# A change to a kernel

A Trainium2 kernel in raw Bass. Each change is traced through the code before it is run; then its result is given, and at the end why.

## The inputs

The reference program's inputs, by name, type and shape:

~~~text
x: float32 [2, 512, 144]
cond_1152: float32 [2, 144]
L0_cond_W_qkv: float32 [144, 432]
L0_cond_b_qkv: float32 [432]
L0_cond_W_proj: float32 [144, 144]
L0_cond_b_proj: float32 [144]
L0_cond_W_fc1: float32 [144, 576]
L0_cond_b_fc1: float32 [576]
L0_cond_W_fc2: float32 [576, 144]
L0_cond_b_fc2: float32 [144]
L0_cond_W_ada: float32 [144, 864]
L0_cond_b_ada: float32 [864]
L1_cond_Wq: float32 [144, 144]
L1_cond_Wk: float32 [144, 144]
L1_cond_Wv: float32 [144, 144]
L1_cond_Wp: float32 [144, 144]
L1_cond_bp: float32 [144]
L1_cond_W1: float32 [144, 576]
L1_cond_b1: float32 [576]
L1_cond_W2: float32 [576, 144]
L1_cond_b2: float32 [144]
L1_cond_Wa: float32 [144, 864]
L1_cond_ba: float32 [864]
~~~

## The kernel

This version passes the check below. Parts that the changes do not touch are left out, as marked.

~~~python
import concourse.bass as bass
import concourse.mybir as mybir
from contextlib import ExitStack
F32 = mybir.dt.float32
F32R = mybir.dt.float32r
BF16 = mybir.dt.bfloat16
U32 = mybir.dt.uint32
ALU = mybir.AluOpType
ACT = mybir.ActivationFunctionType
AX = mybir.AxisListType
P = 128
B, T, C = 2, 512, 144
L = 2
H = 16
D = C // H
FF = 4 * C
NT = T // P
R = C - P
NG = 4
HG = H // NG
QK = 2 * C
QKW = [128, 128, QK - 256]
FW = [128, 128, 128, 128, FF - 512]
NF = len(FW)
VW = D + 1
CT = 32
SR = 96
EPS = 1e-6
SCALE = float(D) ** -0.5
NEG = -1e30
GELU_C = 0.7978845608028654
GELU_A = 0.044715
Q_RUNS = [(0, 1, 3), (1, 1, 2), (2, 1, 1)]
K_RUNS = [(0, 3, 1), (0, 2, 1), (0, 1, 1)]
PRODUCTS = 6
MROW = PRODUCTS * D
KROWS = 96
SH, SC, GA = 0, 1, 2
def head_items(l, b):
    return ([("stats", l, b, 0), ("norm", l, b, 0), ("hT", l, b, 0, 1), ("hT", l, b, 0, 0)]
            + [("qk", l, b, c) for c in (2, 0, 1)] + [("v", l, b, i) for i in range(2)])
def tail_items(l, b):
    items = [("aT", l, b, 0), ("aT", l, b, 1), ("proj", l, b, 0), ("proj", l, b, 1),
             ("stats", l, b, 1), ("norm", l, b, 1), ("hT", l, b, 1, 1), ("hT", l, b, 1, 0)]
    for c in range(NF + 2):
        if c < NF:
            items.append(("fc1", l, b, c))
        if c >= 1 and c - 1 < NF:
            items.append(("tanh", l, b, c - 1))
        if c >= 2:
            items.append(("gate", l, b, c - 2))
    return items + [("fc2", l, b, 0), ("fc2", l, b, 1)]
SIDE = ([("acol", 0, 0), ("wsplit", 0, 0)] + head_items(0, 0) + head_items(0, 1)
        + tail_items(0, 0) + head_items(1, 0) + tail_items(0, 1) + head_items(1, 1)
        + tail_items(1, 0) + tail_items(1, 1))
WEIGHTS = ([("acol", 0, 1), ("wsplit", 0, 1), ("wsplit", 1, 0), ("wsplit", 1, 1), ("acol", 1, 0), ("acol", 1, 1)]
           + [("agate", l, b) for l in range(L) for b in range(B)])
GROUPS = L * B * NG
BANKS = 7
def keys_of(l, qt):
    return (qt + 1) * P if l else T
def first_query(l, kt):
    return kt * P if l else 0
def steps():
    out = []
    def add(stream, engine, item, ns, *after):
        out.append((stream, engine, item, ns, after))
    cost = {"acol": (800, 350), "agate": (1150, 370), "v": (1000, 370), "proj": (1150, 370), "fc2": (2900, 370)}
    loaded = {("acol", 0, 0): 5500, ("acol", 0, 1): 10000, ("wsplit", 0, 0): 7500, ("wsplit", 0, 1): 12000,
              ("wsplit", 1, 0): 14000, ("wsplit", 1, 1): 16000, ("acol", 1, 0): 18000, ("agate", 0, 0): 9000,
              ("agate", 1, 0): 18000}
    norm = None
    for item in SIDE + WEIGHTS:
        kind, l, *rest = item
        b = rest[0]
        stream = "side" if item in SIDE else "weights"
        if kind in cost:
            after = {"acol": [], "agate": [],
                     "v": [("DVE", ("hT", l, b, 0, 0))],
                     "proj": [("ACT", ("aT", l, b, 0)), ("ACT", ("aT", l, b, 1)), ("POOL", ("agate", l, b))],
                     "fc2": [("DVE", ("gate", l, b, NF - 1))]}[kind]
            add(stream, "PE", item, cost[kind][0], *after, loaded.get(item, 0))
            add(stream, "DVE", item, cost[kind][1], ("PE", item))
            if kind == "agate":
                add(stream, "POOL", item, 3200, ("DVE", item), 66000)
            if kind == "fc2" and l == L - 1:
                add("side", "SP", item, 500, ("DVE", item))
        elif kind == "wsplit":
            add(stream, "ACT", item, 1700, loaded[item])
            if stream == "side":
                add(stream, "DVE", item, 1100, ("ACT", item))
            else:
                add(stream, "POOL", item, 6500 if b else 3500, ("ACT", item), 25000)
        elif kind == "stats":
            k = rest[1]
            last = ("proj", l, b) if k else ("fc2", l - 1, b)
            add("side", "DVE", item, 1500, *([("DVE", (*last, i)) for i in range(2)] if l or k else []))
            add("side", "POOL", item, 960, ("DVE", item))
        elif kind == "norm":
            after = [("POOL", ("stats", *item[1:]))]
            if norm:
                after += [("PE", ("hT", *norm[1:], r)) for r in range(2)]
            norm = item
            add("side", "DVE", item, 1060, *after)
        elif kind == "hT":
            k, r = rest[1:]
            add("side", "PE", item, 250 if r else 850, ("DVE", ("norm", l, b, k)))
            add("side", "ACT", item, 660, ("PE", item), ("DVE", ("acol", l, k)))
            add("side", "DVE", item, 1350 if r else 1050, ("ACT", item))
        elif kind == "qk":
            add("side", "PE", item, 860, ("DVE", ("hT", l, b, 0, 0)), ("POOL", ("wsplit", l, 0)) if l else ("DVE", ("wsplit", 0, 0)))
            add("side", "ACT", item, 480, ("PE", item))
            add("side", "DVE", item, 1700, ("ACT", item))
            c = rest[1]
            after = [("PE", ("scores", (b + 1) * NG - 1, 15))] if l and c < 2 else []
            add("side", "SP", item, (4500, 6000, 900)[c], ("DVE", item), *after)
        elif kind == "aT":
            add("side", "PE", item, 250 if rest[1] else 450, ("DVE", ("o", (l * B + b + 1) * NG - 1)))
            add("side", "ACT", item, 480, ("PE", item))
        elif kind == "fc1":
            c = rest[1]
            mlp = [("DVE", ("gate", *((l, 0) if b else (l - 1, 1)), c))] if l or b else [("POOL", ("wsplit", 1, 1)), ("PE", ("agate", 1, B - 1))]
            add("side", "PE", item, 860, ("DVE", ("hT", l, b, 1, 0)), ("POOL", ("wsplit", l, 1)))
            add("side", "ACT", item, 960, ("PE", item), *mlp)
            if l == 0:
                add("side", "DVE", item, 1000, ("ACT", item))
        elif kind == "tanh" and l == 0:
            add("side", "ACT", item, 520, ("DVE", ("fc1", *item[1:])))
        elif kind == "gate":
            add("side", "DVE", item, 620, ("ACT", ("fc1" if l else "tanh", *item[1:])))
    for g in range(GROUPS):
        l, b = g // (B * NG), g // NG % B
        for u in range(HG * NT):
            w = keys_of(l, u % NT)
            add("max", "PE", ("max", g, u), w / 2.4 + 60 * l, ("SP", ("qk", l, b, 1)))
            add("max", "DVE", ("max", g, u), w / 0.96 + 65, ("PE", ("max", g, u)),
                *([("POOL", ("msplit", g - 2))] if g >= 2 else []))
# ... lines 138 to 155 left out
READER = {"hT": "ACT", "qk": "DVE", "fc1": "ACT", "aT": "ACT", "mT": "ACT", "scores": "ACT"}
ENGINES = ("PE", "ACT", "DVE", "POOL", "SP")
HOLD = {"attend": 3, "max": 3}
OTHERS, CALM = 2, 5
HANDOVER = 150
WINDOW = 0
def plan():
    queues, cost, after, behind, inf = {}, {}, {}, {}, float("inf")
    for stream, engine, item, ns, follows in steps():
# ... lines 165 to 171 left out
    def chain_from(step):
        stack = [step]
        while stack:
            top = stack[-1]
            open_ones = [x for x in behind.get(top, []) if x not in urgency]
            if open_ones:
                stack.extend(open_ones)
            else:
                urgency[top] = cost[top] + HANDOVER * 0 + max([urgency[x] for x in behind.get(top, [])], default=0)
                stack.pop()
# ... lines 182 to 186 left out
    done, order = {}, {engine: [] for engine in ENGINES}
    bank, before, holder = {}, {}, [(None, None)] * BANKS
# ... lines 189 to 235 left out
        start, _, engine, stream, item, k = best
# ... lines 237 to 245 left out
ORDER, BANK, BEFORE = plan()
def ordinals(kinds):
    return {item: n for n, item in enumerate((item for item in SIDE if item[0] in kinds), 1)}
def two_block_kernel(nc, a, out):
    ctx = ExitStack()
    def sb(name, shape, dt=F32):
        return ctx.enter_context(nc.sbuf_tensor(name, shape, dt))
    def ps(name, shape):
        return ctx.enter_context(nc.psum_tensor(name, shape, F32))
    def sem(name):
        return ctx.enter_context(nc.semaphore(name))
    with ctx:
# ... lines 258 to 261 left out
        onesb = sb("onesb", [P, T], BF16)
        zerosb = sb("zerosb", [P, T], BF16)
# ... lines 264 to 274 left out
        cond = sb("cond", [P, 4, B])
        cond_r = sb("cond_r", [R + 1, 4, B])
        cond_w = sb("cond_w", [P, B, P])
        cond_wr = sb("cond_wr", [R + 1, B, P])
        mod = [sb(f"mod{l}", [P, 2, 2, B]) for l in range(L)]
        mod_r = [sb(f"mod_r{l}", [R, 2, 2, B]) for l in range(L)]
        X = [sb(f"X{b}", [P, NT, C]) for b in range(B)]
# ... lines 282 to 291 left out
        parts = sb("parts", [P, 3, 3, T], BF16)
        rest = sb("rest", [P, T])
        QS = [sb(f"QS{b}", [P, H, T], BF16) for b in range(B)]
        KS = [sb(f"KS{b}", [P, H, T], BF16) for b in range(B)]
        gates = [[sb(f"gates{l}{b}", [P, 2, C]) for b in range(B)] for l in range(L)]
        V = [sb(f"V{b}", [P, NT, H, VW]) for b in range(B)]
# ... lines 298 to 302 left out
        OT = sb("OT", [P, T])
# ... lines 304 to 306 left out
        aT_r = sb("aT_r", [SR, T])
        xh = sb("xh", [P, NF, T])
        U = sb("U", [P, NF, T])
# ... lines 310 to 318 left out
        PB = [ps(f"PB{k}", [P, T]) for k in range(BANKS)]
        OB = ps("OB", [P, T])
        def bank_of(item):
            return PB[BANK[item]][:, :]
        scratch = nc.dram_tensor("qk_parts", [L, B, 2, 3, D, H, T], BF16, kind="Internal").ap()
# ... lines 324 to 329 left out
        rows_zero = sem("rows_zero")
        filled_first = sem("filled_first")
        filled = sem("filled")
        q_zeroed = [sem(f"q_zeroed{b}") for b in range(B)]
        k_zeroed = [sem(f"k_zeroed{b}") for b in range(B)]
# ... lines 335 to 339 left out
        silu_ready = sem("silu_ready")
        high_w = sem("high_w")
        low_w = [sem(f"low_w{l}{k}") for l in range(L) for k in range(2)]
        wide_ready = sem("wide_ready")
        split = sem("split")
        gw_filled = sem("gw_filled")
        gated = sem("gated")
        outputs_filled = sem("outputs_filled")
        stats_ready = sem("stats_ready")
        rstd_ready = sem("rstd_ready")
        normed = sem("normed")
        bank_full = [sem(f"bank_full{k}") for k in range(BANKS)]
        bank_free = [sem(f"bank_free{k}") for k in range(BANKS)]
        high_ready = sem("high_ready")
        parts_ready = sem("parts_ready")
        parts_out = sem("parts_out")
        stacked = [[sem(f"stacked{p}{i}") for i in range(2)] for p in range(L * B)]
        msplit_ready = sem("msplit_ready")
        m_in = [sem(f"m_in{i}") for i in range(2)]
        pv_done = sem("pv_done")
        o_ready = sem("o_ready")
        u_ready = sem("u_ready")
        t_ready = sem("t_ready")
        g_ready = sem("g_ready")
        stored = sem("stored")
# ... lines 365 to 368 left out
        STATS = ordinals(("stats",))
        NORM = ordinals(("norm",))
        QKN = ordinals(("qk",))
        GATE = ordinals(("gate",))
        HTN = ordinals(("hT",))
        GELU_U = {i: n for n, i in enumerate((i for i in SIDE if i[0] == "fc1" and i[1] == 0), 1)}
        NSTACK = len(Q_RUNS) + len(K_RUNS)
        def full(eng, item):
            eng.wait_ge(bank_full[BANK[item]], nth[item])
        def released(eng, item):
            eng.wait_ge(bank_free[BANK[item]], nth[item])
        def attended(eng, g, kt):
            eng.wait_ge(pv_done, g * NT + kt + 1)
        def before(l, b):
            return (l, 0) if b else (l - 1, 1)
        def lb(g):
            return g // (B * NG), g // NG % B, g % NG * HG
        def by_part(w):
            v = w.rearrange("p (s h d) -> p s d h", s=2, h=H)
            return v[:, :, 0:D - 1, :], v[:, :, D - 1, :]
        def in_part(w):
            return (w[:, 0:2 * P].rearrange("p (s d h) -> p s d h", s=2, h=H),
                    w[:, 2 * P:QK].rearrange("p (s h) -> p s h", s=2))
        def pieces(l, k):
            n = R + 1
            if k:
                s, r = w_fc1_s[l], raw_r[l][1]
                return [(raw[l][1], w_fc1[l][0][:, :], w_fc1[l][1][:, :]), (r, s[0:n, :], s[64:64 + n, :])]
            s, r = w_qkv_s[l], raw_r[l][0]
            out = [*zip(by_part(raw[l][0]), in_part(w_qk[l][0][:, :]), in_part(w_qk[l][1][:, :]))]
            out += [*zip(by_part(r[:, 0:QK]), in_part(s[0:n, 0:QK]), in_part(s[64:64 + n, 0:QK]))]
            return out + [(r[:, QK:], s[0:n, QK:], s[64:64 + n, QK:])]
        def low_values(eng, l, k, link):
            for n, (whole, high, low) in enumerate(pieces(l, k), 1):
                ins = eng.tensor_tensor(low, whole, high.bitcast(F32), ALU.subtract)
                if n < len(pieces(l, k)):
                    link(ins)
            return ins
        block = ctx.enter_context(nc.Block())
        @block.sync
        def _(sp):
            sp.dma_start(cond[:, 0, :], a["cond_1152"][0:P]).then_inc(cond_in, 16)
            sp.dma_start(cond_r[0:R, 0, :], a["cond_1152"][P:C]).then_inc(cond_in, 16)
            row = lambda v: v.rearrange("(a n) -> a n", a=1)
            ada = [("L0_cond_W_ada", "L0_cond_b_ada"), ("L1_cond_Wa", "L1_cond_ba")]
            qkv = [[("L0_cond_W_qkv", i * C) for i in range(3)], [("L1_cond_Wq", 0), ("L1_cond_Wk", 0), ("L1_cond_Wv", 0)]]
            def load_ada(l, k, n=1):
                w, bias = (a[name] for name in ada[l])
                cols = slice(k * 3 * C, (k + n) * 3 * C)
                sp.dma_start(w_ada[l][:, cols], w[0:P, cols]).then_inc(ada_in[l][k], 16)
                sp.dma_start(w_ada_r[l][0:R, cols], w[P:C, cols]).then_inc(ada_in[l][k], 16)
                sp.dma_start(w_ada_r[l][R:R + 1, cols], row(bias)[:, cols]).then_inc(ada_in[l][k], 16)
            def load_x(b):
                sp.dma_start(X[b][:, :, :], a["x"][b].rearrange("(t p) c -> p t c", p=P)).then_inc(x_in[b], 16)
# ... lines 423 to 435 left out
            def load_fc1(l):
                w1, b1 = (a[n] for n in names[l][2:4])
                sp.dma_start(raw[l][1], w1[0:P, :]).then_inc(fc1_in[l], 16)
                sp.dma_start(raw_r[l][1][0:R], w1[P:C, :]).then_inc(fc1_in[l], 16)
                sp.dma_start(raw_r[l][1][R:R + 1], row(b1)).then_inc(fc1_in[l], 16)
            def load_out(l):
                wp, bp, _, _, w2, b2 = (a[n] for n in names[l])
                sp.dma_start(w_proj[l][:, :], wp[0:P, :]).then_inc(proj_in[l], 16)
                sp.dma_start(w_proj_r[l][0:R], wp[P:C, :]).then_inc(proj_in[l], 16)
                sp.dma_start(w_proj_r[l][R:R + 1], row(bp)).then_inc(proj_in[l], 16)
                sp.dma_start(w_fc2[l][:, 0:4, :], w2[0:4 * P, :].rearrange("(c p) n -> p c n", p=P)).then_inc(proj_in[l], 16)
                sp.dma_start(w_fc2[l][0:FW[4], 4, :], w2[4 * P:FF, :]).then_inc(proj_in[l], 16)
                sp.dma_start(w_fc2[l][FW[4]:FW[4] + 1, 4, :], row(b2)).then_inc(proj_in[l], 16)
            def load_rest(part):
                if part == 0:
                    load_fc1(0)
                    for i, name in enumerate(("L1_cond_Wq", "L1_cond_Wk")):
                        sp.dma_start(raw[1][0][:, i * C:(i + 1) * C], a[name][0:P, :]).then_inc(qkv_in[1], 16)
                    for i, name in enumerate(("L1_cond_Wq", "L1_cond_Wk", "L1_cond_Wv")):
                        sp.dma_start(raw_r[1][0][0:R, i * C:(i + 1) * C], a[name][P:C, :]).then_inc(qkv_in[1], 16)
                    sp.dma_start(w_v[1][:, :], a["L1_cond_Wv"][0:P, :]).then_inc(qkv_in[1], 16)
                    load_fc1(1)
                    load_ada(1, 0, 2)
                else:
                    load_out(0)
                    load_out(1)
            load_rest(0)
            for item in ORDER["SP"]:
                kind, *args = item
                if kind == "qk":
                    l, b, c = args
                    sp.wait_ge(parts_ready, QKN[item])
                    if c == 2:
                        for i in range(2):
                            sp.dma_start(scratch[l, b, i, :, D - 1].rearrange("s h t -> h s t"),
                                         parts[i * H:(i + 1) * H, 2, :, :]).then_inc(parts_out, 16)
                        continue
                    sp.dma_start(scratch[l, b, c, :, 0:D - 1].rearrange("s d h t -> (d h) s t"),
                                 parts[:, c, :, :]).then_inc(parts_out, 16)
                    sp.wait_ge(parts_out, 64 * (l * B + b) + 48 + 16 * c)
                    if c == 0:
                        sp.wait_ge(rows_zero, 2)
                    if l:
                        full(sp, ("scores", (b + 1) * NG - 1, HG * NT - 1))
                    else:
                        sp.wait_ge((k_zeroed if c else q_zeroed)[b], 1)
                    dst, runs = (KS[b], K_RUNS) if c else (QS[b], Q_RUNS)
                    if l == 0 and c:
                        sp.dma_start(dst[MROW:MROW + 3, :, :],
                                     onesb[0:3, None, :].to_broadcast([3, H, T])).then_inc(stacked[b][0], 16)
                    for i, (h0, h1) in enumerate(((0, HG), (HG, H))):
                        done = stacked[l * B + b][i]
                        row0 = 0
                        for first, n, times in runs:
                            src = scratch[l, b, c, first:first + n, :, h0:h1, :]
                            if times > 1:
                                src = src.to_broadcast([times, D, h1 - h0, T])
                            rows = D * n * times
                            sp.dma_start(dst[row0:row0 + rows, h0:h1, :], src).then_inc(done, 16)
                            row0 += rows
                        if l and c == 0:
                            sp.dma_start(dst[MROW:MROW + 3, h0:h1, :],
                                         zerosb[0:3, None, :].to_broadcast([3, h1 - h0, T])).then_inc(done, 16)
                    if (l, b, c) == (0, 0, 1):
                        load_rest(1)
                elif kind == "fc2":
                    l, b, i = args
                    released(sp, item)
                    sp.dma_start(out[b, 2 * i * P:2 * (i + 1) * P, :].rearrange("(t p) c -> p t c", p=P),
                                 X[b][:, 2 * i:2 * i + 2, :]).then_inc(stored, 16)
            sp.wait_ge(stored, 16 * 2 * B)
        @block.gpsimd
        def _(pool):
            chain = [0]
            def link(ins):
                chain[0] += 1
                ins.then_inc(pool_step, 1)
                pool.wait_ge(pool_step, chain[0])
# ... lines 514 to 530 left out
            ins.then_inc(filled, 1)
            nc.gpsimd.memset(onesb[0:3, :], 1.0).then_inc(rows_zero, 1)
            nc.gpsimd.memset(zerosb[0:3, :], 0.0).then_inc(rows_zero, 1)
            def gate_weights(l, b):
                released(pool, ("agate", l, b))
                pool.wait_ge(proj_in[l], 16 * 6)
                pool.wait_ge(gw_filled, 1)
                g = gates[l][b]
                nc.gpsimd.tensor_tensor(g_proj[l][b][:, :], w_proj[l][:, :], g[:, 0, :], ALU.mult)
                nc.gpsimd.tensor_tensor(g_proj_r[l][b][0:R + 1, :], w_proj_r[l][:, :], g[0:R + 1, 0, :], ALU.mult)
                for c in range(NF):
                    w = FW[c] + (c == NF - 1)
                    last = nc.gpsimd.tensor_tensor(g_fc2[l][b][0:w, c, :], w_fc2[l][0:w, c, :], g[0:w, 1, :], ALU.mult)
                last.then_inc(gated, 1)
            for item in ORDER["POOL"]:
                kind, *args = item
                if kind == "stats":
# ... lines 548 to 552 left out
                    if STATS[item] == 1:
                        for i in range(B):
                            nc.gpsimd.memset(QS[i][0:KROWS, :, :].bitcast(U32), 0).then_inc(q_zeroed[i], 1)
                            nc.gpsimd.memset(KS[i][0:KROWS, :, :].bitcast(U32), 0).then_inc(k_zeroed[i], 1)
                        for i in range(L):
                            for j in range(B):
# ... lines 559 to 566 left out
                elif kind == "wsplit":
                    l, k = args
                    pool.wait_ge(high_w, 2 * l + k + 1)
                    low_values(nc.gpsimd, l, k, link).then_inc(low_w[2 * l + k], 1)
                    pool.wait_ge(low_w[2 * l + k], 1)
                elif kind == "agate":
# ... lines 573 to 584 left out
                elif kind == "mT":
                    g, = args
                    l, b, h = lb(g)
                    released(pool, item)
                    pool.dma_start(QS[b][MROW:MROW + 3, h:h + HG, :], mT[:, g % 2, :]).then_inc(m_in[g % 2], 16)
        @block.scalar
        def _(act):
            act.wait_ge(silu_ready, 1)
            nc.scalar.activation(cond[:, 2, :], cond[:, 1, :], ACT.Tanh)
            nc.scalar.activation(cond_r[0:R, 2, :], cond_r[0:R, 1, :], ACT.Tanh).then_inc(th_ready, 1)
            for item in ORDER["ACT"]:
                kind, *args = item
                if kind == "wsplit":
                    l, k = args
                    act.wait_ge(fc1_in[l] if k else qkv_in[l], 48 if k else (96 if l else 64))
                    act.wait_ge(filled if l or k else filled_first, 1)
                    for whole, high, low in pieces(l, k):
                        nc.scalar.activation(high, whole, ACT.Copy)
# ... lines 603 to 610 left out
                elif kind == "hT":
                    l, b, k, r = args
                    full(act, item)
                    released(act, ("acol", l, k))
                    m = (mod_r if r else mod)[l]
                    dst, n = (hT_r, R) if r else (hT, P)
                    nc.scalar.activation(dst[:, :], bank_of(item)[0:n, :], ACT.Identity, scale=m[:, k, SC, b:b + 1],
                                         bias=m[:, k, SH, b:b + 1]).then_inc(bank_free[BANK[item]], 1)
                elif kind == "qk":
                    l, b, c = args
                    full(act, item)
                    if QKN[item] > 3:
                        act.wait_ge(parts_out, 64 * ((QKN[item] - 1) // 3))
                    w = QKW[c]
                    nc.scalar.activation(parts[0:w, c, 0, :], bank_of(item)[0:w, :], ACT.Copy).then_inc(high_ready, 1)
                elif kind == "mT":
                    g, = args
                    full(act, item)
                    if g >= 2:
                        act.wait_ge(m_in[g % 2], 16 * (g // 2))
                    nc.scalar.activation(mT[:, g % 2, :], bank_of(item).bitcast(BF16)[0:3 * HG, 0:T],
                                         ACT.Copy).then_inc(bank_free[BANK[item]], 1)
                elif kind == "scores":
# ... lines 634 to 639 left out
                    nc.scalar.activation(probs[:, kt % 2, j, q0:T], bank_of(item)[:, q0:T],
                                         ACT.Exp, scale=SCALE).then_inc(bank_free[BANK[item]], 1)
                elif kind == "oT":
                    g, = args
# ... lines 644 to 646 left out
                    if g == 0:
                        act.wait_ge(low_w[2], 1)
                    nc.scalar.activation(OT[:, :], OB[:, :], ACT.Copy).then_inc(o_ready, 1)
                elif kind == "aT":
                    l, b, r = args
                    full(act, item)
                    if (l, b, r) == (0, 0, 1):
                        act.wait_ge(outputs_filled, 1)
                    dst, n = (aT_r[0:R, :], R) if r else (aT[:, :], P)
                    nc.scalar.activation(dst, bank_of(item)[0:n, :], ACT.Copy).then_inc(bank_free[BANK[item]], 1)
                elif kind == "fc1":
                    l, b, c = args
                    full(act, item)
                    last_use = ("gate", *before(l, b), c)
                    if last_use in GATE:
                        act.wait_ge(g_ready, GATE[last_use])
                    if (l, b, c) == (0, 0, 0):
                        act.wait_ge(low_w[3], 1)
                        full(act, ("acol", 1, 1))
                        full(act, ("agate", 1, B - 1))
                    w = FW[c]
                    nc.scalar.activation(U[0:w, c, :], bank_of(item)[0:w, :], ACT.Tanh if l else ACT.Square, scale=0.5)
                    nc.scalar.activation(xh[0:w, c, :], bank_of(item)[0:w, :], ACT.Copy,
                                         scale=0.5).then_inc(bank_free[BANK[item]], 1)
                elif kind == "tanh":
                    l, b, c = args
                    act.wait_ge(u_ready, GELU_U[("fc1", l, b, c)])
                    w = FW[c]
                    nc.scalar.activation(U[0:w, c, :], U[0:w, c, :], ACT.Tanh).then_inc(t_ready, 1)
        @block.vector
        def _(dve):
            chain = [0]
            def link(ins):
                chain[0] += 1
                ins.then_inc(dve_step, 1)
                dve.wait_ge(dve_step, chain[0])
            nc.vector.memset(cond_r[:, 3, :], 1.0)
            nc.vector.memset(w_qkv_s[0][:, :].bitcast(F32), 0.0).then_inc(filled_first, 1)
            dve.wait_ge(cond_in, 32)
            nc.vector.tensor_scalar(cond[:, 1, :], cond[:, 0, :], 0.5, None, ALU.mult)
            nc.vector.tensor_scalar(cond_r[0:R, 1, :], cond_r[0:R, 0, :], 0.5, None, ALU.mult).then_inc(silu_ready, 1)
            nc.vector.memset(hT_s[0:32, :].bitcast(F32), 1.0)
            nc.vector.memset(hT_s[32:64, :].bitcast(F32), 0.0)
            nc.vector.memset(hT_s[64:SR, :].bitcast(F32), 1.0)
            dve.wait_ge(th_ready, 1)
            dve.wait_ge(silu_ready, 1)
            nc.vector.scalar_tensor_tensor(cond[:, 3, :], cond[:, 2, :], 1.0, cond[:, 1, :], ALU.add, ALU.mult)
            nc.vector.scalar_tensor_tensor(cond_r[0:R, 3, :], cond_r[0:R, 2, :], 1.0, cond_r[0:R, 1, :],
                                           ALU.add, ALU.mult).then_inc(silu_ready, 1)
            dve.wait_ge(silu_ready, 2)
            for b in range(B):
                nc.vector.tensor_copy(cond_w[:, b, :], cond[:, 3, b:b + 1].to_broadcast([P, P]))
                ins = nc.vector.tensor_copy(cond_wr[:, b, :], cond_r[:, 3, b:b + 1].to_broadcast([R + 1, P]))
            ins.then_inc(wide_ready, 1)
            for b in range(B):
                nc.vector.memset(V[b][:, :, :, D:VW], 1.0)
            nc.vector.memset(OB[:, :], 0.0)
            nc.vector.memset(aT_r[:, :], 1.0).then_inc(outputs_filled, 1)
            last_norm = None
            for item in ORDER["DVE"]:
                kind, *args = item
                bank = bank_of(item) if item in BANK else None
                if kind == "wsplit":
                    dve.wait_ge(high_w, 1)
                    low_values(nc.vector, 0, 0, lambda ins: None).then_inc(low_w[0], 1)
                elif kind == "acol":
                    l, k = args
                    full(dve, item)
# ... lines 715 to 723 left out
                elif kind == "stats":
                    l, b, k = args
                    if (l, k) == (0, 0):
                        dve.wait_ge(x_in[b], 16)
                    else:
                        for i in range(2):
# ... lines 730 to 735 left out
                    link(ins)
                    nc.vector.tensor_scalar(veps[:, :], mean[:, :, 1], EPS, None, ALU.add).then_inc(stats_ready, 1)
                elif kind == "norm":
                    l, b, k = args
                    dve.wait_ge(rstd_ready, STATS[("stats", l, b, k)])
                    dve.wait_ge(stats_ready, STATS[("stats", l, b, k)])
                    if last_norm:
                        for r in range(2):
                            full(dve, ("hT", *last_norm[1:], r))
                    last_norm = item
                    for t in range(NT):
                        ins = nc.vector.tensor_scalar(hn[:, t, :], X[b][:, t, :], mean[:, t, 0:1],
                                                      rstd[:, t:t + 1], ALU.subtract, ALU.mult)
                    ins.then_inc(normed, 1)
                elif kind == "hT":
                    l, b, k, r = args
                    released(dve, item)
                    if r:
                        nc.vector.tensor_copy(hT_s[64:64 + R, :], hT_r[:, :])
                        link(nc.vector.tensor_copy(hT_s[0:R, :], hT_r[:, :]))
                        nc.vector.tensor_tensor(hT_s[32:32 + R, :], hT_r[:, :], hT_s[0:R, :].bitcast(F32),
                                                ALU.subtract).then_inc(split, 1)
                    else:
                        link(nc.vector.tensor_copy(hT_p[0][:, :], hT[:, :]))
                        nc.vector.tensor_tensor(hT_p[1][:, :], hT[:, :], hT_p[0][:, :].bitcast(F32),
                                                ALU.subtract).then_inc(split, 1)
                elif kind == "qk":
                    l, b, c = args
                    w = QKW[c]
                    dve.wait_ge(high_ready, QKN[item])
                    if QKN[item] > 1:
                        dve.wait_ge(parts_ready, QKN[item] - 1)
                    hi, mid, lo = (parts[0:w, c, i, :] for i in range(3))
                    nc.vector.tensor_tensor(rest[0:w, :], bank[0:w, :], hi, ALU.subtract).then_inc(bank_free[BANK[item]], 1)
                    released(dve, item)
                    link(nc.vector.tensor_copy(mid, rest[0:w, :]))
                    nc.vector.tensor_tensor(lo, rest[0:w, :], mid, ALU.subtract).then_inc(parts_ready, 1)
                elif kind == "v":
                    l, b, i = args
# ... lines 775 to 780 left out
                elif kind == "max":
# ... lines 782 to 784 left out
                    if g >= 2 and u == 0:
                        dve.wait_ge(msplit_ready, g - 1)
                    nc.vector.tensor_reduce(negm[:, g % 2, qt, j:j + 1], bank[:, 0:keys_of(g // (B * NG), qt)],
                                            AX.X, ALU.max, negate=True).then_inc(bank_free[BANK[item]], 1)
                elif kind == "o":
# ... lines 790 to 792 left out
                    if l == 0 and g % NG == 0:
                        for i in ((1,) if b else (0, 2)):
                            dve.wait_ge(low_w[i], 1)
                    if l and g % NG == 0:
                        full(dve, ("aT", l - 1, b, 1))
                    o = bank[:, :].rearrange("p (t j c) -> p t j c", t=NT, j=HG)
                    link(nc.vector.reciprocal(rden[:, :, :], o[:, :, :, D]))
                    nc.vector.tensor_tensor(at[b][:, :, h * D:(h + HG) * D].rearrange("p t (j d) -> p t j d", j=HG),
                                            o[:, :, :, 0:D], rden[:, :, :, None].to_broadcast([P, NT, HG, D]),
                                            ALU.mult).then_inc(bank_free[BANK[item]], 1)
                elif kind in ("proj", "fc2"):
                    l, b, i = args
                    full(dve, item)
                    x = X[b][:, 2 * i:2 * i + 2, :]
                    ins = nc.vector.tensor_tensor(x, x, bank[:, 0:2 * C].rearrange("p (t c) -> p t c", t=2), ALU.add)
                    ins.then_inc(bank_free[BANK[item]], 1)
                elif kind == "fc1":
                    l, b, c = args
                    w = FW[c]
                    released(dve, item)
                    u = U[0:w, c, :]
                    link(nc.vector.tensor_scalar(u, u, 8 * GELU_C * GELU_A, 2 * GELU_C, ALU.mult, ALU.add))
                    nc.vector.tensor_tensor(u, u, xh[0:w, c, :], ALU.mult).then_inc(u_ready, 1)
                elif kind == "gate":
                    l, b, c = args
                    w = FW[c]
                    if l == 0:
                        dve.wait_ge(t_ready, GELU_U[("fc1", l, b, c)])
                    released(dve, ("fc1", l, b, c))
                    u = U[0:w, c, :]
                    nc.vector.scalar_tensor_tensor(u, u, 1.0, xh[0:w, c, :], ALU.add, ALU.mult).then_inc(g_ready, 1)
        @block.tensor
        def _(pe):
            pe.wait_ge(consts, 2)
            def wide_product(bank, w, w_s, c0, n):
                cols = slice(c0, c0 + n)
                nc.tensor.matmul(bank[0:n, :], w[0][:, cols], hT_p[0][:, :], start=True, stop=False)
                nc.tensor.matmul(bank[0:n, :], w[0][:, cols], hT_p[1][:, :], start=False, stop=False)
                nc.tensor.matmul(bank[0:n, :], w[1][:, cols], hT_p[0][:, :], start=False, stop=False)
                return nc.tensor.matmul(bank[0:n, :], w_s[:, cols], hT_s[:, :], start=False, stop=True)
            for item in ORDER["PE"]:
# ... lines 834 to 838 left out
                if kind == "acol":
                    l, k = args
                    pe.wait_ge(silu_ready, 2)
                    pe.wait_ge(ada_in[l][0 if l else k], 48)
                    for r, n in enumerate((P, R)):
                        for s in range(2):
# ... lines 845 to 849 left out
                elif kind == "agate":
                    l, b = args
                    pe.wait_ge(wide_ready, 1)
                    for k in range(2):
                        pe.wait_ge(ada_in[l][0 if l else k], 48)
                        c0 = (3 * k + GA) * C
                        o = bank[:, k * C:(k + 1) * C]
# ... lines 857 to 859 left out
                elif kind == "hT":
                    l, b, k, r = args
                    pe.wait_ge(normed, NORM[("norm", l, b, k)])
                    for t in range(NT):
                        src = hn[:, t, P:C] if r else hn[:, t, 0:P]
# ... lines 865 to 867 left out
                elif kind == "qk":
                    l, b, c = args
                    pe.wait_ge(split, HTN[("hT", l, b, 0, 0)])
                    pe.wait_ge(low_w[2 * l], 1)
                    wide_product(bank, w_qk[l], w_qkv_s[l], c * P, QKW[c]).then_inc(filled_bank, 1)
                elif kind == "v":
# ... lines 874 to 876 left out
                        o = bank[:, t * C:(t + 1) * C]
                        nc.tensor.matmul(o, hT[:, tok], w_v[l][:, :], start=True, stop=False)
                        ins = nc.tensor.matmul(o, hT_s[:, tok], w_qkv_s[l][:, QK:3 * C], start=False, stop=True)
                    ins.then_inc(filled_bank, 1)
                elif kind == "max":
                    g, u = args
                    l, b, h = lb(g)
                    j, qt = divmod(u, NT)
                    if u == 0 and g % NG < 2:
                        pe.wait_ge(stacked[g // NG][g % NG], 16 * (NSTACK + (l or g % NG == 0)))
                    w = keys_of(l, qt)
                    o = bank
                    q = QS[b][0:KROWS, h + j, qt * P:(qt + 1) * P]
                    ins = nc.tensor.matmul(o[:, 0:w], q, KS[b][0:KROWS, h + j, 0:w], start=True, stop=(l == 0))
                    if l:
                        ins = nc.tensor.matmul(o[:, w - P:w], identb[:, :], mask_qk[:, :], start=False, stop=True)
                    ins.then_inc(filled_bank, 1)
                elif kind == "mT":
                    g, = args
                    pe.wait_ge(msplit_ready, g + 1)
                    for t in range(NT):
                        ins = nc.tensor.transpose(bank.bitcast(BF16)[0:3 * HG, t * P:(t + 1) * P],
                                                  msp[:, t, :, :].rearrange("p s j -> p (s j)"), identb[:, :])
                    ins.then_inc(filled_bank, 1)
                elif kind == "scores":
# ... lines 902 to 904 left out
                    if u == 0:
                        pe.wait_ge(m_in[g % 2], 16 * (g // 2 + 1))
                    q0 = first_query(l, kt)
                    ins = nc.tensor.matmul(bank[:, q0:T], KS[b][0:KROWS, h + j, kt * P:(kt + 1) * P],
# ... lines 909 to 912 left out
                elif kind == "pv":
# ... lines 914 to 916 left out
                    if kt == 0 and g:
                        pe.wait_ge(o_ready, g)
                    if g == 0 and kt == 0:
                        pe.wait_ge(outputs_filled, 1)
                    if kt == 0 and g % NG == 0:
                        for i in range(2):
# ... lines 923 to 928 left out
                elif kind == "o":
                    g, = args
                    pe.wait_ge(o_ready, g + 1)
                    for t in range(NT):
                        ins = nc.tensor.transpose(bank[:, t * P:(t + 1) * P], OT[:, t * P:(t + 1) * P], ident[:, :])
# ... lines 934 to 942 left out
                elif kind == "proj":
                    l, b, i = args
                    pe.wait_ge(gated, l * B + b + 1)
                    for r in range(2):
                        released(pe, ("aT", l, b, r))
# ... lines 948 to 953 left out
                elif kind == "fc1":
                    l, b, c = args
                    pe.wait_ge(split, HTN[("hT", l, b, 1, 0)])
                    pe.wait_ge(low_w[2 * l + 1], 1)
                    wide_product(bank, w_fc1[l], w_fc1_s[l], c * P, FW[c]).then_inc(filled_bank, 1)
                elif kind == "fc2":
                    l, b, i = args
                    pe.wait_ge(g_ready, GATE[("gate", l, b, NF - 1)])
                    pe.wait_ge(filled_late, 1)
                    for t in range(2):
                        tok = slice((2 * i + t) * P, (2 * i + t + 1) * P)
# ... lines 965 to 969 left out
def kernel(**inputs):
# ... lines 971 to 975 left out
    for name, value in inputs.items():
        v = np.ascontiguousarray(np.asarray(value).T if name == "cond_1152" else value)
        arrays["in_" + name] = v
        aps[name] = nc.dram_tensor("in_" + name, v.shape, mybir.dt.from_np(v.dtype), kind="ExternalInput").ap()
    out = nc.dram_tensor("out", (B, T, C), F32, kind="ExternalOutput").ap()
# ... lines 981 to 984 left out
~~~

## The check

Each version is built for the chip and then run in the instruction-level simulator with its race detector on. The run must end, and the outputs must be finite and agree with the reference within bounds. A version can fail by a data race, a semaphore race, a deadlock, NaN or inf, wrong values, a read of memory that it has not written, or a refusal by the build. The simulator fills memory that was never written with NaN and refuses most reads of bytes that still belong to an earlier tile.

## Change 1, to the kernel above

~~~diff
--- before.py
+++ after.py
@@ -50,7 +50,8 @@
         if c >= 2:
             items.append(("gate", l, b, c - 2))
     return items + [("fc2", l, b, 0), ("fc2", l, b, 1)]
-SIDE = ([("acol", 0, 0), ("wsplit", 0, 0)] + head_items(0, 0) + head_items(0, 1)
+SIDE = ([("stats", 0, 0, 0), ("acol", 0, 0), ("norm", 0, 0, 0), ("wsplit", 0, 0)] + head_items(0, 0)[2:]
+        + head_items(0, 1)
         + tail_items(0, 0) + head_items(1, 0) + tail_items(0, 1) + head_items(1, 1)
         + tail_items(1, 0) + tail_items(1, 1))
 WEIGHTS = ([("acol", 0, 1), ("wsplit", 0, 1), ("wsplit", 1, 0), ("wsplit", 1, 1), ("acol", 1, 0), ("acol", 1, 1)]
@@ -66,9 +67,8 @@
     def add(stream, engine, item, ns, *after):
         out.append((stream, engine, item, ns, after))
     cost = {"acol": (800, 350), "agate": (1150, 370), "v": (1000, 370), "proj": (1150, 370), "fc2": (2900, 370)}
-    loaded = {("acol", 0, 0): 5500, ("acol", 0, 1): 10000, ("wsplit", 0, 0): 7500, ("wsplit", 0, 1): 12000,
-              ("wsplit", 1, 0): 14000, ("wsplit", 1, 1): 16000, ("acol", 1, 0): 18000, ("agate", 0, 0): 9000,
-              ("agate", 1, 0): 18000}
+    loaded = {("acol", 0, 0): 5500, ("wsplit", 0, 0): 7500, ("wsplit", 0, 1): 26000, ("stats", 0, 0, 0): 4500,
+              ("acol", 0, 1): 36000, ("agate", 0, 0): 60000}
     norm = None
     for item in SIDE + WEIGHTS:
         kind, l, *rest = item
@@ -86,22 +86,22 @@
             if kind == "fc2" and l == L - 1:
                 add("side", "SP", item, 500, ("DVE", item))
         elif kind == "wsplit":
-            add(stream, "ACT", item, 1700, loaded[item])
+            add(stream, "ACT", item, 1700, loaded.get(item, 0))
             if stream == "side":
                 add(stream, "DVE", item, 1100, ("ACT", item))
             else:
-                add(stream, "POOL", item, 6500 if b else 3500, ("ACT", item), 25000)
+                add(stream, "POOL", item, 6500 if b else 3500, ("ACT", item))
         elif kind == "stats":
             k = rest[1]
             last = ("proj", l, b) if k else ("fc2", l - 1, b)
-            add("side", "DVE", item, 1500, *([("DVE", (*last, i)) for i in range(2)] if l or k else []))
+            add("side", "DVE", item, 1500, loaded.get(item, 0), *([("DVE", (*last, i)) for i in range(2)] if l or k else []))
             add("side", "POOL", item, 960, ("DVE", item))
         elif kind == "norm":
             after = [("POOL", ("stats", *item[1:]))]
             if norm:
                 after += [("PE", ("hT", *norm[1:], r)) for r in range(2)]
             norm = item
-            add("side", "DVE", item, 1060, *after)
+            add("side", "DVE", item, 1060 if l or b or rest[1] else 3200, *after)
         elif kind == "hT":
             k, r = rest[1:]
             add("side", "PE", item, 250 if r else 850, ("DVE", ("norm", l, b, k)))
@@ -113,7 +113,7 @@
             add("side", "DVE", item, 1700, ("ACT", item))
             c = rest[1]
             after = [("PE", ("scores", (b + 1) * NG - 1, 15))] if l and c < 2 else []
-            add("side", "SP", item, (4500, 6000, 900)[c], ("DVE", item), *after)
+            add("side", "SP", item, (500, 6700, 1000)[c], ("DVE", item), *after)
         elif kind == "aT":
             add("side", "PE", item, 250 if rest[1] else 450, ("DVE", ("o", (l * B + b + 1) * NG - 1)))
             add("side", "ACT", item, 480, ("PE", item))
@@ -123,7 +123,7 @@
             add("side", "PE", item, 860, ("DVE", ("hT", l, b, 1, 0)), ("POOL", ("wsplit", l, 1)))
             add("side", "ACT", item, 960, ("PE", item), *mlp)
             if l == 0:
-                add("side", "DVE", item, 1000, ("ACT", item))
+                add("side", "DVE", item, 620, ("ACT", item))
         elif kind == "tanh" and l == 0:
             add("side", "ACT", item, 520, ("DVE", ("fc1", *item[1:])))
         elif kind == "gate":
@@ -469,34 +469,35 @@
                         for i in range(2):
                             sp.dma_start(scratch[l, b, i, :, D - 1].rearrange("s h t -> h s t"),
                                          parts[i * H:(i + 1) * H, 2, :, :]).then_inc(parts_out, 16)
+                        if l == 0:
+                            sp.wait_ge(k_zeroed[b], 1)
+                            sp.wait_ge(rows_zero, 1)
+                            sp.dma_start(KS[b][MROW:MROW + 3, :, :],
+                                         onesb[0:3, None, :].to_broadcast([3, H, T])).then_inc(stacked[b][0], 16)
                         continue
                     sp.dma_start(scratch[l, b, c, :, 0:D - 1].rearrange("s d h t -> (d h) s t"),
                                  parts[:, c, :, :]).then_inc(parts_out, 16)
-                    sp.wait_ge(parts_out, 64 * (l * B + b) + 48 + 16 * c)
                     if c == 0:
-                        sp.wait_ge(rows_zero, 2)
+                        continue
                     if l:
                         full(sp, ("scores", (b + 1) * NG - 1, HG * NT - 1))
+                        sp.wait_ge(rows_zero, 2)
+                        sp.dma_start(QS[b][MROW:MROW + 3, :, :],
+                                     zerosb[0:3, None, :].to_broadcast([3, H, T])).then_inc(stacked[l * B + b][0], 16)
                     else:
-                        sp.wait_ge((k_zeroed if c else q_zeroed)[b], 1)
-                    dst, runs = (KS[b], K_RUNS) if c else (QS[b], Q_RUNS)
-                    if l == 0 and c:
-                        sp.dma_start(dst[MROW:MROW + 3, :, :],
-                                     onesb[0:3, None, :].to_broadcast([3, H, T])).then_inc(stacked[b][0], 16)
+                        sp.wait_ge(q_zeroed[b], 1)
                     for i, (h0, h1) in enumerate(((0, HG), (HG, H))):
-                        done = stacked[l * B + b][i]
-                        row0 = 0
-                        for first, n, times in runs:
-                            src = scratch[l, b, c, first:first + n, :, h0:h1, :]
-                            if times > 1:
-                                src = src.to_broadcast([times, D, h1 - h0, T])
-                            rows = D * n * times
-                            sp.dma_start(dst[row0:row0 + rows, h0:h1, :], src).then_inc(done, 16)
-                            row0 += rows
-                        if l and c == 0:
-                            sp.dma_start(dst[MROW:MROW + 3, h0:h1, :],
-                                         zerosb[0:3, None, :].to_broadcast([3, h1 - h0, T])).then_inc(done, 16)
-                    if (l, b, c) == (0, 0, 1):
+                        for dst, which, runs in ((QS[b], 0, Q_RUNS), (KS[b], 1, K_RUNS)):
+                            sp.wait_ge(parts_out, 64 * (l * B + b) + 48 + 16 * which)
+                            row0 = 0
+                            for first, n, times in runs:
+                                src = scratch[l, b, which, first:first + n, :, h0:h1, :]
+                                if times > 1:
+                                    src = src.to_broadcast([times, D, h1 - h0, T])
+                                rows = D * n * times
+                                sp.dma_start(dst[row0:row0 + rows, h0:h1, :], src).then_inc(stacked[l * B + b][i], 16)
+                                row0 += rows
+                    if (l, b) == (0, 0):
                         load_rest(1)
                 elif kind == "fc2":
                     l, b, i = args
@@ -665,7 +666,11 @@
                         full(act, ("acol", 1, 1))
                         full(act, ("agate", 1, B - 1))
                     w = FW[c]
-                    nc.scalar.activation(U[0:w, c, :], bank_of(item)[0:w, :], ACT.Tanh if l else ACT.Square, scale=0.5)
+                    if l:
+                        nc.scalar.activation(U[0:w, c, :], bank_of(item)[0:w, :], ACT.Tanh, scale=0.5)
+                    else:
+                        nc.scalar.activation(U[0:w, c, :], bank_of(item)[0:w, :], ACT.Square,
+                                             scale=0.5 * (8 * GELU_C * GELU_A) ** 0.5)
                     nc.scalar.activation(xh[0:w, c, :], bank_of(item)[0:w, :], ACT.Copy,
                                          scale=0.5).then_inc(bank_free[BANK[item]], 1)
                 elif kind == "tanh":
@@ -693,15 +698,16 @@
             nc.vector.scalar_tensor_tensor(cond[:, 3, :], cond[:, 2, :], 1.0, cond[:, 1, :], ALU.add, ALU.mult)
             nc.vector.scalar_tensor_tensor(cond_r[0:R, 3, :], cond_r[0:R, 2, :], 1.0, cond_r[0:R, 1, :],
                                            ALU.add, ALU.mult).then_inc(silu_ready, 1)
-            dve.wait_ge(silu_ready, 2)
-            for b in range(B):
-                nc.vector.tensor_copy(cond_w[:, b, :], cond[:, 3, b:b + 1].to_broadcast([P, P]))
-                ins = nc.vector.tensor_copy(cond_wr[:, b, :], cond_r[:, 3, b:b + 1].to_broadcast([R + 1, P]))
-            ins.then_inc(wide_ready, 1)
-            for b in range(B):
-                nc.vector.memset(V[b][:, :, :, D:VW], 1.0)
-            nc.vector.memset(OB[:, :], 0.0)
-            nc.vector.memset(aT_r[:, :], 1.0).then_inc(outputs_filled, 1)
+            def fill_late():
+                dve.wait_ge(silu_ready, 2)
+                for b in range(B):
+                    nc.vector.tensor_copy(cond_w[:, b, :], cond[:, 3, b:b + 1].to_broadcast([P, P]))
+                    ins = nc.vector.tensor_copy(cond_wr[:, b, :], cond_r[:, 3, b:b + 1].to_broadcast([R + 1, P]))
+                ins.then_inc(wide_ready, 1)
+                for b in range(B):
+                    nc.vector.memset(V[b][:, :, :, D:VW], 1.0)
+                nc.vector.memset(OB[:, :], 0.0)
+                nc.vector.memset(aT_r[:, :], 1.0).then_inc(outputs_filled, 1)
             last_norm = None
             for item in ORDER["DVE"]:
                 kind, *args = item
@@ -747,6 +753,8 @@
                         ins = nc.vector.tensor_scalar(hn[:, t, :], X[b][:, t, :], mean[:, t, 0:1],
                                                       rstd[:, t:t + 1], ALU.subtract, ALU.mult)
                     ins.then_inc(normed, 1)
+                    if NORM[item] == 1:
+                        fill_late()
                 elif kind == "hT":
                     l, b, k, r = args
                     released(dve, item)
@@ -811,8 +819,7 @@
                     w = FW[c]
                     released(dve, item)
                     u = U[0:w, c, :]
-                    link(nc.vector.tensor_scalar(u, u, 8 * GELU_C * GELU_A, 2 * GELU_C, ALU.mult, ALU.add))
-                    nc.vector.tensor_tensor(u, u, xh[0:w, c, :], ALU.mult).then_inc(u_ready, 1)
+                    nc.vector.scalar_tensor_tensor(u, u, 2 * GELU_C, xh[0:w, c, :], ALU.add, ALU.mult).then_inc(u_ready, 1)
                 elif kind == "gate":
                     l, b, c = args
                     w = FW[c]
@@ -883,7 +890,7 @@
                     l, b, h = lb(g)
                     j, qt = divmod(u, NT)
                     if u == 0 and g % NG < 2:
-                        pe.wait_ge(stacked[g // NG][g % NG], 16 * (NSTACK + (l or g % NG == 0)))
+                        pe.wait_ge(stacked[g // NG][g % NG], 16 * (NSTACK + (g % NG == 0)))
                     w = keys_of(l, qt)
                     o = bank
                     q = QS[b][0:KROWS, h + j, qt * P:(qt + 1) * P]
~~~

### Trace

1. The hunks, in order.
- `SIDE`: `stats` and `norm` of (0,0,0) move around `acol` and `wsplit`; this feeds `ORDER`, `BANK` and the ordinals.
- `loaded` and the costs in `steps()`: planned times only.
- SP `qk`: the DMAs from `scratch` to `QS`/`KS`, with `parts_out`, `stacked`, `rows_zero`, `q_zeroed`, `k_zeroed`.
- ACT `fc1`: the scale of `Square` into `U`.
- DVE prologue: the fills of `cond_w`, `cond_wr`, `V`, `OB`, `aT_r` become `fill_late()`, called in the first `norm`.
- DVE `fc1`: two instructions become one `scalar_tensor_tensor`.
- PE `max`: the threshold on `stacked`.

2. `SIDE`. The slice `head_items(0, 0)[2:]` drops exactly `stats` and `norm`, which now stand ahead, so no item is doubled or lost. `STATS` and `NORM` still give the value 1 to (0,0,0). The DVE `stats` waits `x_in[b]` at 16, and the `norm` waits `rstd_ready` and `stats_ready` at 1. Neither needs `acol` or `wsplit`. The counts hold.

3. Planned times. Does an earlier plan make a wait circular? The scheduling lines of `plan` are left out. The printed waits for `wsplit` data (`qkv_in`, `fc1_in`, `filled`, `high_w`, `low_w`) remain at run time. A changed time alone removes no wait; the order it produces cannot be read here.

4. `fill_late()`. It waits `silu_ready` at 2, incremented by DVE earlier in its prologue, so it cannot block on itself. Readers: PE `agate` waits `wide_ready` at 1. PE `pv` at g = 0, kt = 0 waits `outputs_filled` at 1. ACT `aT` (0,0,1) waits `outputs_filled`. All of those waits are kept. Could DVE reach an `agate` evacuation before the first `norm`, while PE waits `wide_ready`? `WEIGHTS` puts `("acol", 0, 1)`, planned at 36000, ahead of every `agate`, and the first `norm` is near the head of the side stream. If streams keep their order, no cycle forms; the selection lines are left out. The `V` ones touch column `D:VW` only, apart from the values used as `V`. The readers remain covered.

5. GELU. Before: `Square(0.5x)` gives x²/4, then times 8·C·A plus 2·C, then times `xh`. After: the scale 0.5·(8·C·A)^0.5 gives 8·C·A·x²/4 directly; DVE then computes (u + 2C)·xh. The same value results. With its middle instruction gone, the removed `link` has no read-after-write left to guard. `released(dve, item)` still orders both ACT writes, `U` and `xh`, before the read, since the increment sits on the later ACT instruction. One fp32 scalar and two SBUF tensors are legal for `scalar_tensor_tensor`. The tanh step still waits `u_ready`. This is sound.

6. `stacked` counts. `NSTACK` = 3 + 3 = 6. For l = 0, i = 0: one DMA of ones plus six gives 7·16 = 112; i = 1 gives 96. For l = 1, i = 0: one DMA of zeros over all H plus six gives 112; i = 1 gives 96. PE waits 16·(6 + (g % NG == 0)), that is 112 and 96. The zeros for heads 4 to 15 are counted under i = 0, which PE has waited for at group 0 before later groups if the max stream runs in order. These agree, and each wait is for the full total of its semaphore.

7. Rows and zero fills. `MROW` = 54, within the 96 rows that Pool clears. The ones DMA into `KS[b][54:57]` follows `k_zeroed[b]`, waited at c = 2. The K runs fill rows 0 to 53 and are issued later on SP, so the earlier wait holds for them. `QS` follows `q_zeroed[b]` at c = 1. `rows_zero` at 1 covers `onesb`, whose memset is the first of two on Pool; `zerosb` is used only after `rows_zero` reaches 2. Does a wait at 1 admit either memset? Both write 0:3 through the same cores: partitions 0 to 2 belong to one Q7 core, which does its own share in order, and the Trainium skill (GPSIMD Engine Reference) says completion joins all cores. The order of the two increments is therefore less plain than before, but it is one engine issuing one after the other. For l = 1 the zeros and the restacking follow `full(sp, ("scores", ...))`, the last reader. That part stands.

8. `parts_out`, first trip (l = 0, b = 0), with c in the order 2, 0, 1.
- c = 2: two DMAs, up to 32.
- c = 0: one DMA to `scratch[0, 0, 0, :, 0:8]`, up to 48, then `continue`. The old line `sp.wait_ge(parts_out, ... + 48 + 16 * c)` used to stand here, before the c = 1 DMA was issued; then only 48 existed and the wait was for all of it.
- c = 1: `sp.dma_start(scratch[l, b, c, ...]).then_inc(parts_out, 16)` raises the reachable total to 64. Only then, in the loop with which = 0, comes `sp.wait_ge(parts_out, 64 * (l * B + b) + 48 + 16 * which)`, that is 48.
Four DMAs with 64 increments are open and the wait asks for 48. The 32 of c = 2 plus the 16 of c = 1 meet it while c = 0 has landed nothing.

9. Is c = 0 ordered before c = 1 by anything else? Before issuing c = 1, SP waits `parts_ready` at 3, raised by DVE after the parts are computed; that says nothing of the c = 0 DMA's completion. ACT for ordinal 3 takes no `parts_out` wait (`QKN[item] > 3` is false); for ordinals 4 to 6 it waits 64, the previous block's total. `k_zeroed`, `q_zeroed` and `rows_zero` come from Pool. Both DMAs are issued from SP, but the Trainium skill (DMA: Bandwidth & Descriptors) states that completion is not FIFO per issuing engine and that two DMAs in flight on one semaphore can fill each other's count. Nothing closes the question.

10. What follows the wait. The Q runs read `scratch[l, b, 0, first:first + n, :, 0:4, :]`, the bytes the c = 0 DMA writes, under the threshold 48. The later wait at 64 comes only before the K runs, after three Q DMAs are issued. So the read of `scratch` is also unordered as data. In a middle trip (l = 0, b = 1) the threshold is 112 with 128 reachable; in the last (l = 1, b = 1) it is 240 with 256 reachable. The same ambiguity exists in all four trips. For l = 1 `full(sp, scores)` adds nothing about the c = 0 DMA.

11. Comparison with the other DMA semaphores. `stacked` is split by p and i, `m_in` by g % 2, `ada_in` by l and k, and `proj_in` is waited at all six. Each is waited at a total that no further DMA in flight can have contributed to. The 48 on `parts_out` is the one printed threshold that breaks this.

12. Weighing. The GELU algebra, the `stacked` totals and the late fills close on printed waits. Order cycles from the new plan are possible but cannot be shown. The fault at `parts_out` exists on every schedule as an ordering gap and is met at the first c = 1 item. The wait itself is ambiguous before the dependent read of `scratch` is issued, so a semaphore race is the expected first report, with a DRAM data race on `scratch` behind it. The version passes only if the detector takes DMAs of one SP queue as completing in order.

Verdict before the run: it fails with a semaphore race (chance of passing: 17 in 100).

### Result

The version failed with a semaphore race.

~~~text
SemaphoreRace: SP (I-94) waits for semaphore $154 parts_out >= 48, which can be met by SP (I-83) (incremented it to 16), SP (I-84) (incremented it to 32), SP (I-89) (incremented it to 48) and also by SP (I-84) (incremented it to 32), SP (I-89) (incremented it to 48), SP (I-91) (incremented it to 64): on hardware the wait may pass after either.
~~~

## Trying a fix

Steps 8 to 10 found this: for block (0, 0), `I-83` and `I-84` are the two c = 2 stores, `I-89` is c = 0, `I-91` is c = 1, and `I-94` asks 48 of an issued 64. The restacking must wait for all four, so 64 per block.

~~~diff
--- before.py
+++ after.py
@@ -489,5 +489,5 @@
                     for i, (h0, h1) in enumerate(((0, HG), (HG, H))):
                         for dst, which, runs in ((QS[b], 0, Q_RUNS), (KS[b], 1, K_RUNS)):
-                            sp.wait_ge(parts_out, 64 * (l * B + b) + 48 + 16 * which)
+                            sp.wait_ge(parts_out, 64 * (l * B + b + 1))
                             row0 = 0
                             for first, n, times in runs:
~~~

Each block's waits now ask 64, 128, 192 and 256, exactly the increments issued by then, and the next block's stores follow the wait. Every `scratch` read therefore follows both stores of its parts. No new count or cycle arises, as all four stores precede the wait. The remaining risk is a hidden second fault: `rows_zero` at 1, the late fills, or the order made by the new plan. Chance of passing: 80 in 100.

The patched version passed the check.

The pass confirms that 64 per block closes the race and that no second fault stopped the check; it was not run on a chip. The patch cures the fault but adds order: "The restacking must wait for all four" is too strong, since the Q runs read neither the i = 1 store of c = 2 nor the c = 1 store. Their overlap with the c = 1 store is given up. A wait for the block's first 48 before the c = 1 DMA would also do. So would one counter per part, if ACT's wait for a block's 64 on `parts_out` is split likewise.

## Why change 1 failed

The deciding rule is in the message and in the Trainium skill (DMA: Bandwidth & Descriptors): completion is not FIFO per issuing engine, and DMAs sharing a semaphore can fill each other's count. A chip could therefore copy stale `scratch` bytes into `QS`; not run. Before the change the wait stood in the c = 0 trip, ahead of the c = 1 DMA, so it asked for the whole total issued.

The trace in hindsight. Step 8 decided it; the message shows the same counts with one of the c = 2 stores as the absent one, where the step left out c = 0. Step 9 excluded other ordering, and step 10's thresholds recount to 112 of 128 and 240 of 256. Steps 3 and 4 rested on left-out scheduling lines. The patched version keeps the new plan, `fill_late()`, the GELU form, the `stacked` totals and `rows_zero` at 1, so the check objects to none of them there. The unordered read of `scratch` has the same root, and the wait for the whole total orders it too.

To carry over. When a change defers a wait past the issue of a further DMA on the same semaphore, recount what is reachable at the wait. A threshold below that total names which DMAs have landed only if every increment that it does not count is ordered after the wait or after the increments that it counts. ACT's wait for 64 in block (0, 1) is safe in this way, because SP issues that block's stores only after its own wait for 64.
